# A change to a kernel

A Trainium2 kernel in raw Bass. Each change is traced through the code before it is run; then its result is given, and at the end why.

## The kernel

This version passes the check below. Parts that the changes do not touch are left out, as marked.

~~~python
from contextlib import ExitStack
import numpy as np
import concourse.bass as bass
from concourse import mybir
F32 = mybir.dt.float32
BF16 = mybir.dt.bfloat16
I32 = mybir.dt.int32
ALU = mybir.AluOpType
ACT = mybir.ActivationFunctionType
AX = mybir.AxisListType.X
P = 128
D = 128
SEQS = 8
T = 512
NT = T // P
TILES = SEQS * NT
HEADS = 16
HD = D // HEADS
LATENT = 32
FF = 352
FFC = 3
BLK = 16
EXPERTS = 32
SLOT_TILES = 96
HALF = HEADS // 2
GROUP = 4
STEP_GROUPS = 3
FIRST, ROUND_STEPS, ROUNDS = 6, 4, 2
AFTER = FIRST + ROUND_STEPS * ROUNDS
EXPERT_STEPS = range(FIRST, AFTER)
assert SLOT_TILES == STEP_GROUPS * GROUP * len(EXPERT_STEPS)
LOAD_TILES = SLOT_TILES + STEP_GROUPS * GROUP
EPS = 1e-5
SCALE = float(1.0 / np.sqrt(np.float32(HD)))
Q_PARTS = (0, 0, 0, 1, 1, 2)
K_PARTS = (0, 1, 2, 0, 1, 0)
PRODUCT_ROWS = len(Q_PARTS) * HD
BIAS_ROWS = NT * 2 * 3
MAX_ROW = PRODUCT_ROWS + BIAS_ROWS
ROWS = MAX_ROW + 3
A_ROWS = MAX_ROW
NEG = -1e30
ROUND = 1.5 * 2.0 ** 23
def score_units(layer):
    a, b = [], []
    if layer == 1:
        a = [(i, [2 * p, 2 * p + 1]) for p in range(HALF // 2) for i in range(NT)]
        b = [(kt, [h]) for kt in range(NT) for h in range(HALF)]
    else:
        for i in (3, 2, 1, 0):
            n = {3: 2, 2: 2, 1: 4, 0: 8}[i]
            a += [(i, list(range(h, h + n))) for h in range(0, HALF, n)]
        for kt in range(NT):
            n = {0: 1, 1: 1, 2: 2, 3: 4}[kt]
            b += [(kt, list(range(h, h + n))) for h in range(0, HALF, n)]
    return a, b
STEPS = 2 * SEQS + 2
PV_LAG = 2
def projections(layer):
    return ["C", "Q", "K"] if layer == 0 else ["Q", "K"]
def script(layer, k):
    a, b = score_units(layer)
    out = []
    if k == 0:
        out += [("PJ", p) for p in projections(layer)]
    units_a = list(range(len(a))) if k < 2 * SEQS else []
    units_b = list(range(len(b))) if k >= 2 else []
    side = []
    if 1 <= k <= 2 * SEQS:
        side.append(("MT", 0))
    if k % 2 == 0 and k < 2 * SEQS:
        side.append(("V", 0))
    if layer == 0 and k >= 4 and k % 2 == 0:
        side += [("LS", 0), ("LN", 0)]
    if k % 2 == 0 and k // 2 + 1 < SEQS:
        side += [("PN", p) for p in projections(layer)]
    if k % 2 == 1 and k >= 3:
        side.append(("OT", 0))
    if layer == 0 and k >= 4 and k % 2 == 0:
        side += [("XT", 0), ("LG", 0)]
    if layer == 1 and k in EXPERT_STEPS:
        side += [(what, e) for what in ("EX", "EH", "EY") for e in range(STEP_GROUPS)]
    if layer == 1 and k in (AFTER, AFTER + 1):
        side += [(what, b) for b in range(4 * (k - AFTER), 4 * (k - AFTER) + 4) for what in ("CT", "CB")]
    held = 4 if (k % 2 == 1 and k >= 3 and units_a) else 0
    body_a = units_a[:len(units_a) - held]
    late_a = units_a[len(units_a) - held:]
    done_b = 0
    n_slots = max(len(body_a), 1)
    next_a = 0
    for s in range(n_slots):
        if s < len(body_a) and next_a <= s:
            out.append(("A", body_a[next_a]))
            next_a += 1
        if side and side[0] == ("EH", 1):
            out.append(side.pop(0))
            if next_a < len(body_a):
                out.append(("A", body_a[next_a]))
                next_a += 1
            out.append(side.pop(0))
        upto = len(units_b) * (s + 1) // n_slots
        while done_b < upto:
            out.append(("B", done_b))
            if done_b >= PV_LAG:
                out.append(("PV", done_b - PV_LAG))
            done_b += 1
        if side and side[0] != ("EH", 1) and (s % 2 == 1 or (len(side) > (n_slots - s) // 2 and s)):
            out.append(side.pop(0))
    out += side
    if units_b:
        out += [("PV", m) for m in range(len(units_b) - PV_LAG, len(units_b))]
        out.append(("OC", 0))
    if k % 2 == 1 and k >= 3:
        tail = [("OT", 1), ("ONT", 0), ("WO", 0)]
        if late_a:
            out.append(("A", late_a[0]))
            for n, item in enumerate(tail):
                out += [item, ("A", late_a[n + 1])]
        else:
            out += tail
    if layer == 0 and k == STEPS - 1:
        out += [("LS", 0), ("LN", 0), ("XT", 0), ("LG", 0)]
    if layer == 1 and k < 4:
        routed = []
        for item in out:
            routed.append(item)
            if item[0] == "A" and item[1] % 4 == 3:
                m = 4 * k + item[1] // 4
                routed += [("R", m)] + {5: [("RS", 0), ("RS", 1)], 6: [("RC", 0), ("RC", 1)]}.get(m, [])
        out = routed
    return out
class Counts:
    def __init__(self, per_step):
        self.c = [0]
        for n in per_step:
            self.c.append(self.c[-1] + n)
        self.round = self.c[FIRST + ROUND_STEPS] - self.c[FIRST]
        assert self.c[AFTER] - self.c[FIRST] == ROUNDS * self.round
    def at(self, k, g):
        return self.c[k] + g * self.round if FIRST <= k < FIRST + ROUND_STEPS else self.c[k]
def run_steps(engine, step):
    for k in range(FIRST):
        step(k, 0)
    with engine.Fori(0, ROUNDS) as g:
        for r in range(ROUND_STEPS):
            step(FIRST + r, g)
    for k in range(AFTER, STEPS):
        step(k, 0)
MISC = ("PJ", "PN", "V", "MT", "OT", "ONT", "WO", "EX", "EH", "EY", "XT", "LG", "RS", "RC", "CT", "CB")
class Net:
    def __init__(self, nc, ins, out):
        self.nc, self.ins, self.out = nc, ins, out
        self.ctx = ExitStack()
    def sb(self, name, shape, dt=F32, ctx=None):
        return (ctx or self.ctx).enter_context(self.nc.sbuf_tensor(name, shape, dt))
    def pb(self, name, shape, dt=F32, ctx=None):
        return (ctx or self.ctx).enter_context(self.nc.psum_tensor(name, shape, dt))
    def sem(self, name, ctx=None):
        return (ctx or self.ctx).enter_context(self.nc.semaphore(name))
    def dram(self, name, shape, dt=F32):
        return self.nc.dram_tensor(name, shape, dt, kind="Internal").ap()
def load_constants(n, f):
# ... lines 163 to 190 left out
    A = HEADS + 1
# ... lines 192 to 198 left out
    with ExitStack() as k, nc.Block() as block:
# ... lines 200 to 209 left out
        def _(act):
            act.wait_ge(v, 2)
            act.activation(e[:], neg[:], ACT.Exp).then_inc(a, 1)
            act.wait_ge(v, 3)
            act.activation(e[:], e[:], ACT.Ln).then_inc(a, 1)
# ... lines 215 to 238 left out
        def _(pool):
            for dst, src in ((n.identb, "c_ident"), (n.mask_q, "c_mask_q"), (n.mask_k, "c_mask_k"),
                             (n.dist, "c_dist"), (n.upper, "c_upper")):
                pool.dma_start(dst[:], I[src]).then_inc(n.const_sem, 16)
# ... lines 243 to 252 left out
            def then(ins):
                nonlocal step
                ins.then_inc(v, 1)
                step += 1
                dve.wait_ge(v, step)
# ... lines 258 to 276 left out
MIDS_LOW = (0.25, 0.75, 1.25, 1.75)
def quant_scales(dve, ab, am, sc, rs, half, sem, base):
    dve.tensor_reduce(am, ab, AX, ALU.max).then_inc(sem, 1)
    dve.wait_ge(sem, base + 1)
    dve.tensor_scalar(sc, am, 1.0 / 6.0, 1e-12, ALU.mult, ALU.max).then_inc(sem, 1)
    dve.wait_ge(sem, base + 2)
    dve.tensor_scalar(half, sc, 0.5, None, ALU.mult).then_inc(sem, 1)
    dve.reciprocal(rs, sc).then_inc(sem, 1)
def quant_grid(dve, a, u, t, sem, base):
    quant_grid_first(dve, a, u, t, sem, base)
    quant_grid_middle(dve, a, u, t, sem, base)
    quant_grid_last(dve, a, u, t, sem, base)
def quant_grid_first(dve, a, u, t, sem, base):
    dve.tensor_scalar(u, a, 5.0, 2.0, ALU.is_gt, ALU.mult).then_inc(sem, 1)
    dve.tensor_scalar(t, a, MIDS_LOW[0], None, ALU.is_gt).then_inc(sem, 1)
    dve.wait_ge(sem, base + 1)
    dve.scalar_tensor_tensor(u, a, 3.5, u, ALU.is_gt, ALU.add).then_inc(sem, 1)
    dve.wait_ge(sem, base + 2)
    dve.scalar_tensor_tensor(t, a, MIDS_LOW[1], t, ALU.is_gt, ALU.add).then_inc(sem, 1)
def quant_grid_middle(dve, a, u, t, sem, base):
    dve.wait_ge(sem, base + 3)
    dve.scalar_tensor_tensor(u, a, 2.5, u, ALU.is_gt, ALU.add).then_inc(sem, 1)
    dve.wait_ge(sem, base + 4)
    dve.scalar_tensor_tensor(t, a, MIDS_LOW[2], t, ALU.is_gt, ALU.add).then_inc(sem, 1)
def quant_grid_last(dve, a, u, t, sem, base):
    dve.wait_ge(sem, base + 6)
    dve.scalar_tensor_tensor(t, a, MIDS_LOW[3], t, ALU.is_gt, ALU.add).then_inc(sem, 1)
    dve.wait_ge(sem, base + 7)
    dve.scalar_tensor_tensor(t, u, 2.0, t, ALU.mult, ALU.add).then_inc(sem, 1)
SCALES_INC, GRID_INC = 4, 8
def bc(ap, n):
    return ap.unsqueeze(2).broadcast_to([ap.shape[0], ap.shape[1], n])
def blocks(ap):
    return ap.rearrange("p (m k) -> p m k", k=BLK)
# ... lines 311 to 342 left out
            def _(act):
                act.wait_ge(s, TILES + 7)
                act.activation(sd[:], m2[:], ACT.Sqrt).then_inc(s_sd, 1)
def prepare_ffn_weights(n, c):
    nc, I = n.nc, n.ins
    W = 2 * FFC * D + FF
    n.wguT = n.sb("wguT", [P, 2 * FF], ctx=c)
    n.wdT = n.sb("wdT", [P, FFC, D], ctx=c)
    with ExitStack() as k:
# ... lines 352 to 356 left out
        am, sc, rs, hs = (n.sb(f"w_{x}", [P, W // BLK], ctx=k) for x in ("am", "sc", "rs", "hs"))
# ... lines 358 to 362 left out
        with nc.Block() as block:
            @block.scalar
            def _(act):
                act.activation(ab[:], w[:], ACT.Abs).then_inc(signed, 1)
                act.activation(sg[:], w[:], ACT.Sign).then_inc(signed, 1)
                act.wait_ge(turned, 2)
                act.activation(n.wguT[:, 0:FF], ps[:, 0, 0:FF], ACT.Copy).then_inc(kept, 1)
                act.activation(n.wguT[:, FF:2 * FF], ps[:, 1, 0:FF], ACT.Copy).then_inc(kept, 1)
                act.wait_ge(turned, 3)
                act.activation(n.wdT[:, 0:2, :], ps[:, 2, 0:2 * D].rearrange("p (c d) -> p c d", c=2),
                               ACT.Copy).then_inc(kept, 1)
                act.activation(n.wdT[0:rem, 2, :], ps[0:rem, 2, 2 * D:3 * D], ACT.Copy).then_inc(kept, 1)
                act.wait_ge(kept, 4)
            @block.vector
            def _(dve):
                dve.wait_ge(signed, 1)
                quant_scales(dve, blocks(ab[:]), am[:], sc[:], rs[:], hs[:], scaled, 0)
                dve.wait_ge(normed, 1)
                quant_grid(dve, ab[:], u[:], t[:], gridded, 0)
            @block.gpsimd
            def _(pool):
                pool.wait_ge(scaled, SCALES_INC)
                pool.tensor_tensor(blocks(ab[:]), blocks(ab[:]), bc(rs[:], BLK), ALU.mult).then_inc(normed, 1)
                pool.wait_ge(gridded, GRID_INC)
                pool.tensor_tensor(blocks(t[:]), blocks(t[:]), bc(hs[:], BLK), ALU.mult).then_inc(quantised, 1)
                pool.wait_ge(quantised, 1)
                pool.wait_ge(signed, 2)
                pool.tensor_tensor(t[:], t[:], sg[:], ALU.mult).then_inc(quantised, 1)
# ... lines 391 to 405 left out
    def iteration(it, shift):
        for off, f in stages:
            b = it + off
            if 0 <= b < SEQS:
                f(b + 2 * shift, b % 2)
# ... lines 411 to 417 left out
def ffn(n):
    nc = n.nc
    HW = NT * FF
    with ExitStack() as c:
# ... lines 422 to 441 left out
        S = {x: n.sem("ffn_" + x, c) for x in (
# ... lines 443 to 448 left out
        with nc.Block() as block:
# ... lines 450 to 482 left out
                def s3(b, p):
                    dve.wait_ge(S["x_div"], b + 1)
                    if not (isinstance(b, int) and b < 2):
                        dve.wait_ge(S["xq_turned"], b - 1)
                    quant_grid(dve, buf["xab"][:, p], buf["xu"][:], buf["xt"][:, p], S["x_grid"], GRID_INC * b)
                def s5(b, p):
                    if not (isinstance(b, int) and b < 2):
                        dve.wait_ge(S["h_split"], 2 * (b - 1))
                    multiply(b, p, (0, 1))
                def multiply(b, p, tiles):
                    for i in tiles:
                        dve.wait_ge(S["silu"], NT * b + i + 1)
                        dve.tensor_tensor(buf["hv"][:, p, i * FF:(i + 1) * FF], ps_u[:, i % 2, 0:FF],
                                          silu[:, i % 2, :], ALU.mult).then_inc(S["h_ready"], 1)
                def s6(b, p):
                    dve.wait_ge(S["h_split"], 2 * b + 1)
                    if not (isinstance(b, int) and b < 2):
                        dve.wait_ge(S["h_q"], 2 * (b - 1))
                    quant_scales(dve, blocks(buf["hab"][:, p]), buf["ham"][:], buf["hsc"][:],
                                 buf["hrs"][:, p], buf["hhs"][:, p], S["h_scaled"], SCALES_INC * b)
                def s5_rest(b, p):
                    multiply(b, p, (2, 3))
                def s8(b, p):
                    dve.wait_ge(S["h_div"], b + 1)
                    if not (isinstance(b, int) and b < 2):
                        dve.wait_ge(S["hq_turned"], FFC * (b - 1))
                    quant_grid_first(dve, buf["hab"][:, p], buf["hu"][:], buf["ht"][:, p], S["h_grid"], GRID_INC * b)
                def s8_middle(b, p):
                    quant_grid_middle(dve, buf["hab"][:, p], buf["hu"][:], buf["ht"][:, p], S["h_grid"], GRID_INC * b)
                def s8_last(b, p):
                    quant_grid_last(dve, buf["hab"][:, p], buf["hu"][:], buf["ht"][:, p], S["h_grid"], GRID_INC * b)
                def s10(b, p):
                    dve.wait_ge(S["down"], b + 1)
                    xv = n.x[:, bass.ds(b * NT, NT), :]
                    dve.tensor_tensor(xv, ps_d[:], xv, ALU.add).then_inc(S["added"], 1)
# ... lines 518 to 522 left out
                def a1(b, p):
                    act.wait_ge(S["normed"], NT * b + NT)
                    if not (isinstance(b, int) and b < 2):
                        act.wait_ge(S["x_grid"], GRID_INC * (b - 1))
                        act.wait_ge(S["x_q"], 2 * (b - 1))
                    act.activation(buf["xab"][:, p], buf["xv"][:, p], ACT.Abs).then_inc(S["x_split"], 1)
                    act.activation(buf["xsg"][:, p], buf["xv"][:, p], ACT.Sign).then_inc(S["x_split"], 1)
                def a1_rest(b, p):
                    act.wait_ge(S["xn_turned"], b + 1)
                    if not (isinstance(b, int) and b < 2):
                        act.wait_ge(stored[p], 8 * (b - p))
                    act.activation(xnT[:, p, :], ps_n[:], ACT.Copy).then_inc(S["xn_kept"], 1)
                def a5(b, p):
                    act.wait_ge(S["xq_turned"], b + 1)
                    if not (isinstance(b, int) and b < 1):
                        act.wait_ge(S["gate_up"], NT * b)
                    act.activation(xqT[:], ps_x[:], ACT.Copy).then_inc(S["xq_kept"], 1)
                    for i in range(NT):
                        act.wait_ge(S["gate_up"], NT * b + i + 1)
                        if i >= 2:
                            act.wait_ge(S["h_ready"], NT * b + i - 1)
                        elif not (isinstance(b, int) and b < 1):
                            act.wait_ge(S["h_ready"], NT * b + i - 1)
                        act.activation(silu[:, i % 2, :], ps_g[:, i % 2, 0:FF], ACT.Silu).then_inc(S["silu"], 1)
                def a6(b, p):
                    act.wait_ge(S["h_ready"], NT * b + NT)
                    if not (isinstance(b, int) and b < 2):
                        act.wait_ge(S["h_grid"], GRID_INC * (b - 1))
                        act.wait_ge(S["h_q"], 2 * (b - 1))
                    act.activation(buf["hab"][:, p], buf["hv"][:, p], ACT.Abs).then_inc(S["h_split"], 1)
                    act.activation(buf["hsg"][:, p], buf["hv"][:, p], ACT.Sign).then_inc(S["h_split"], 1)
                def a10(b, p):
                    for q in range(FFC):
                        act.wait_ge(S["hq_turned"], FFC * b + q + 1)
                        if not (isinstance(b, int) and b < 1):
                            act.wait_ge(S["down"], b)
                        r = P if q < 2 else rem
                        act.activation(hqT[0:r, q, :], ps_h[0:r, :], ACT.Copy).then_inc(S["hq_kept"], 1)
                run_ffn_steps(act, [(0, a6), (-1, a10), (2, a1), (2, a1_rest), (1, a5)])
            @block.gpsimd
            def _(pool):
# ... lines 564 to 567 left out
                def divide(w, b, p):
                    pool.wait_ge(S[w + "_scaled"], SCALES_INC * (b + 1))
                    v = blocks(buf[w + "ab"][:, p])
                    pool.tensor_tensor(v, v, bc(buf[w + "rs"][:, p], BLK), ALU.mult).then_inc(S[w + "_div"], 1)
                def scale(w, b, p):
                    pool.wait_ge(S[w + "_grid"], GRID_INC * (b + 1))
                    v = blocks(buf[w + "t"][:, p])
                    pool.tensor_tensor(v, v, bc(buf[w + "hs"][:, p], BLK), ALU.mult).then_inc(S[w + "_q"], 1)
                    pool.wait_ge(S[w + "_q"], 2 * b + 1)
                    pool.wait_ge(S[w + "_split"], 2 * b + 2)
                    pool.tensor_tensor(buf[w + "t"][:, p], buf[w + "t"][:, p], buf[w + "sg"][:, p],
                                       ALU.mult).then_inc(S[w + "_q"], 1)
# ... lines 580 to 583 left out
            def _(pe):
                def p1(b, p):
                    pe.wait_ge(S["normed"], NT * b + NT)
                    if not (isinstance(b, int) and b < 1):
                        pe.wait_ge(S["xn_kept"], b)
                    for i in range(NT):
                        m = pe.transpose(ps_n[:, i * P:(i + 1) * P], buf["xv"][:, p, i * D:(i + 1) * D], n.ident[:])
                    m.then_inc(S["xn_turned"], 1)
                def p5(b, p):
# ... lines 593 to 599 left out
                    for i in range(NT):
# ... lines 601 to 603 left out
                        pe.matmul(ps_u[:, i % 2, 0:FF], xqT[:, i * P:(i + 1) * P], n.wguT[:, FF:2 * FF],
                                  start=True, stop=True).then_inc(S["gate_up"], 1)
                def p10(b, p):
                    pe.wait_ge(S["h_q"], 2 * b + 2)
# ... lines 608 to 625 left out
def allocate_attention_weights(n, c, layer):
    rows = {"q": P, "k": P, "v": P, "o": P, "bv": 1, "bo": 1, "dkv": P, "bq": P, "bqs": P, "bk": P}
    cols = {"dkv": LATENT, "bq": 1, "bqs": 1, "bk": 1}
    n.aw[layer] = {x: n.sb(f"aw{layer}_{x}", [m, cols.get(x, D)], ctx=c)
                   for x, m in rows.items() if (x in ("q", "k", "v", "o") or (x == "dkv") == (layer == 0))}
def load_attention_weights(n, sp, layer):
# ... lines 632 to 643 left out
    for j in range(4):
        for r in range(4):
            loads.append((a["o"][32 * j + HD * r:32 * j + HD * (r + 1), :], wo_v[j, r]))
    for dst, src in loads:
        sp.dma_start(dst, src).then_inc(n.aw_loaded[layer], 16)
    return 16 * len(loads)
def prepare_values(n):
    n.V = n.sb("V", [P, 2, NT, 4, 4, 32])
# ... lines 652 to 654 left out
        def _(dve):
            dve.memset(n.V[:], 0.0).then_inc(zeroed, 1)
            dve.wait_ge(zeroed, 1)
            for r in range(4):
                col = 16 * (1 - r // 2) + r % 2
                for p in range(2):
                    dve.memset(n.V[:, p, :, r, :, col], 1.0).then_inc(ones, 1)
            dve.wait_ge(ones, 8)
def attention(n, layer):
    nc, I = n.nc, n.ins
    with ExitStack() as c:
        L = f"a{layer}_"
        wq, wk, wv, wo, bk, bqs, bv, bo, wdkv = (n.aw[layer].get(x) for x in ("q", "k", "v", "o", "bk", "bqs", "bv", "bo", "dkv"))
        ckv = n.sb(L + "ckv", [LATENT, 2, T], ctx=c) if layer == 0 else None
        Q, K, V = n.Q, n.K, n.V
        xnT = n.sb(L + "xnT", [P, 2, T], ctx=c)
        qkf = n.sb(L + "qkf", [P, 2, T], ctx=c)
        parts = n.sb(L + "parts", [P, 2, 3, T], BF16, ctx=c)
        maxes = n.sb(L + "maxes", [P, 2, NT, HALF], ctx=c)
        nm = n.sb(L + "nm", [HALF, T], ctx=c)
        mparts = n.sb(L + "mparts", [HALF, 2, 3, T], BF16, ctx=c)
        Pt = n.sb(L + "Pt", [P, 4, T], ctx=c)
        Ob = n.sb(L + "Ob", [P, 2, T], ctx=c)
        rden = n.sb(L + "rden", [P, 2, 4 * NT, 2], ctx=c)
        ON = n.sb(L + "ON", [P, NT, D], ctx=c)
        ONT = n.sb(L + "ONT", [P, T], ctx=c)
        psA = n.pb(L + "psA", [P, 2, 2, T], ctx=c)
        psB = n.pb(L + "psB", [P, 2, T], ctx=c)
        psO = n.pb(L + "psO", [P, T], ctx=c)
        psM = n.pb(L + "psM", [P, T], ctx=c)
        scr = n.dram(L + "stack", (2, 2, HEADS, PRODUCT_ROWS, T), BF16)
        a_ready = n.sem(L + "scores_for_max_ready", c)
        a_free = n.sem(L + "maxima_taken", c)
        b_ready = n.sem(L + "scores_for_exp_ready", c)
        p_ready = n.sem(L + "exp_ready", c)
        pv_done = n.sem(L + "pv_done", c)
        misc_ready = n.sem(L + "misc_ready", c)
        misc_free = n.sem(L + "misc_read", c)
# ... lines 693 to 701 left out
        if layer == 0:
            xn1 = n.sb("xn1", [P, NT, D], ctx=c)
            xnT1 = n.sb("xnT1", [P, T], ctx=c)
            stats = n.sb("ln_stats", [P, NT, 6], ctx=c)
            mean, dm, m2, sd, rstd = (n.sb("ln_" + x, [P, NT], ctx=c) for x in ("mean", "dm", "m2", "sd", "rstd"))
            ln_step, sd_ready, xn_ready, xnT1_stored, eyes = (
                n.sem(x, c) for x in ("ln_step", "sd_ready", "xn_ready", "xnT1_stored", "alpha_eyes"))
            bias_rows = n.sem("bias_rows_loaded", c)
            bias_scaled, xn_copied = n.sem("bias_scaled", c), n.sem("xn_copied", c)
        xnT_dram = n.xnT_dram if layer == 0 else n.xnT1_dram
        xn_all = n.slots_flat[:, 0:TILES * D].rearrange("p (t d) -> p t d", d=D)
        units_a, units_b = score_units(layer)
        scripts = [script(layer, k) for k in range(STEPS)]
        def counts(*kinds):
            return Counts([sum(x[0] in kinds for x in scripts[k]) for k in range(STEPS)])
        nA, nB, nM, nO = counts("A"), counts("B"), counts(*MISC), counts("OC")
        nMT = counts("MT")
        nQK = Counts([sum(x[0] in ("PJ", "PN") and x[1] != "C" for x in scripts[k]) for k in range(STEPS)])
        nOT = counts("OT")
        def misc_index(k, g, pos):
            return nM.at(k, g) + sum(x[0] in MISC for x in scripts[k][:pos])
        def loads(hb, g):
            return hb // 4 + 1 + g
        if layer == 1:
            G3 = STEP_GROUPS
            xs = n.slots_flat[:, 0:G3 * GROUP * D].rearrange("p (e t d) -> p e t d", e=G3, t=GROUP)
            wsz = 2 * D + 1
            w0 = G3 * GROUP * D
            ew = n.slots_flat[:, w0:w0 + G3 * GROUP * wsz].rearrange("p (e t h) -> p e t h", e=G3, t=GROUP)
# ... lines 731 to 734 left out
            E = EXPERTS
# ... lines 736 to 740 left out
            CMP = LOAD_TILES // 2
            cmp = work[0:1, 0:CMP * E].rearrange("p (t e) -> p t e", e=E)
            eq = n.sb("r_eq", [P, TILES, E], ctx=c)
# ... lines 744 to 763 left out
        def ln_sequence(k, g):
            return (k - 4) // 2 + 2 * g if k % 2 == 0 else SEQS - 1
        def expert_round(k, g):
            return k - FIRST + 1 + ROUND_STEPS * g
        with nc.Block() as block:
            @block.sync
            def _(sp):
                def load_xnT(b, p):
                    sp.dma_start(xnT[:, p, :], xnT_dram[bass.ds(b, 1)].rearrange("o d t -> d (o t)")
                                 ).then_inc(xnT_loaded[p], 16)
                def write_parts(k, g, p, last):
                    q_done = nQK.at(k, g) + (2 if k == 0 and p == 1 else 0) + 2
                    copies = [(s, r, part) for s, which in enumerate((Q_PARTS, K_PARTS)) for r, part in enumerate(which)]
                    if not last:
                        sp.wait_ge(parts_ready, q_done)
                    for s, r, part in (copies[-1:] if last else copies[:-1]):
                        sp.dma_start(scr[p, s, :, r * HD:(r + 1) * HD, :], parts[:, s, part, :]).then_inc(parts_written, 16)
                    if not last:
                        return
                    sp.wait_ge(parts_written, 16 * 12 * (q_done // 2) if isinstance(q_done, int)
                               else 16 * 12 * (nQK.at(k, 0) // 2 + 1) + 16 * 12 * (nQK.round // 2) * g)
                def write_first(which):
                    sp.wait_ge(parts_ready, which + 1)
                    for r, part in enumerate((Q_PARTS, K_PARTS)[which]):
                        sp.dma_start(scr[0, which, :, r * HD:(r + 1) * HD, :], parts[:, which, part, :]).then_inc(parts_written, 16)
                def load_stack(hb, p):
                    t = hb % 2
                    for s, dst in enumerate((Q, K)):
                        sp.dma_start(dst[0:PRODUCT_ROWS, hb % 4],
                                     scr[p, s, HALF * t:HALF * (t + 1)].rearrange("h r t -> r h t")
                                     ).then_inc(stack_loaded[hb % 4], 16)
                load_xnT(0, 0)
                def load_weights(e, first_tile):
                    for t in range(GROUP):
                        x = sp.value_load(n.tile_expert[0:1, bass.ds(first_tile + t, 1)], min_val=0, max_val=EXPERTS - 1)
                        sp.dma_start(ew[:, e, t, :], I["expert_w"][bass.ds(x, 1)].rearrange("o d h -> d (o h)")
                                     ).then_inc(w_loaded[e], 16)
                def slot_rows(dram, group):
                    return dram.rearrange("(g t p) d -> g p t d", t=GROUP, p=P)[bass.ds(group, 1)].rearrange("o p t d -> p (o t) d")
                def store_x(b0, b1):
                    sp.dma_start(out_v[:, b0 * NT:b1 * NT, :], n.x[:, b0 * NT:b1 * NT, :]).then_inc(out_stored, 16)
                def step(k, g):
# ... lines 806 to 835 left out
                    if k + 2 < 2 * SEQS:
                        if k >= 2:
                            sp.wait_ge(b_ready, nB.at(k, g) + len(units_b))
                        if k % 2 == 0:
                            write_parts(k, g, (k // 2 + 1) % 2, True)
# ... lines 841 to 843 left out
                    if layer == 0 and k >= AFTER:
                        slot = (k - 2) % 4
                        sp.wait_ge(b_ready, nB.at(k, g) + len(units_b))
                        sp.dma_start(Q[PRODUCT_ROWS:MAX_ROW, slot],
                                     n.qrows[HALF * (slot % 2):HALF * (slot % 2 + 1)].rearrange("h r t -> r h t")
# ... lines 849 to 869 left out
            def _(pe):
                def step(k, g):
                    t = k % 2
                    for pos, (what, arg) in enumerate(scripts[k]):
# ... lines 874 to 917 left out
                        elif what in ("RS", "RC"):
                            pe.wait_ge(count_ready, 1)
                            ones = n.ones_b if what == "RS" else n.upper
                            pe.matmul(psM[:], ones[:], count.rearrange("p t e -> p (t e)")[:, arg * T:(arg + 1) * T],
                                      start=True, stop=True).then_inc(misc_ready, 1)
                        elif what == "CT":
                            if arg == 0:
# ... lines 925 to 928 left out
                        elif what == "CB":
                            for i in range(NT):
                                m = pe.matmul(psM[:, i * D:(i + 1) * D], ct[:, i * P:(i + 1) * P], n.b2[:], start=True, stop=True)
                            m.then_inc(misc_ready, 1)
                        elif what == "EX":
# ... lines 934 to 937 left out
                        elif what == "EH":
                            pe.wait_ge(w_loaded[arg], 16 * GROUP * expert_round(k, g))
                            for i in range(GROUP):
                                m = pe.matmul(psM[:, i * P:(i + 1) * P], ew[:, arg, i, 0:D], xT[:, arg, i * P:(i + 1) * P],
                                              start=True, stop=True)
                            m.then_inc(misc_ready, 1)
                        elif what == "EY":
                            for i in range(GROUP):
                                m = pe.matmul(psM[:, i * D:(i + 1) * D], hT[:, arg, i * P:(i + 1) * P], ew[:, arg, i, D:2 * D],
                                              start=True, stop=True)
                            m.then_inc(misc_ready, 1)
                        elif what == "A":
                            i, heads = units_a[arg]
                            u = nA.at(k, g) + arg
                            par = (nA.c[k] + arg) % 2
# ... lines 953 to 957 left out
                            per_bank = T // w
                            for x, h in enumerate(heads):
                                o = psA[:, par, x // per_bank, (x % per_bank) * w:(x % per_bank + 1) * w]
                                pe.matmul(o, Q[0:A_ROWS, k % 4, h, i * P:(i + 1) * P], K[0:A_ROWS, k % 4, h, 0:w],
                                          start=True, stop=False)
                                m = diagonal(pe, o[:, i * P:(i + 1) * P], HALF * t + h, n.mask_q, 2)
                            m.then_inc(a_ready, 1)
                        elif what == "B":
                            kt, heads = units_b[arg]
                            u = nB.at(k, g) + arg
                            slot = (k - 2) % 4
                            if arg == 0:
                                pe.wait_ge(max_loaded[slot], 48 * loads(k - 2, g))
                            if nB.c[k] + arg >= 2:
                                pe.wait_ge(p_ready, u - 1)
                            q0 = 0 if layer == 1 else kt * P
                            w = T - q0
                            for x, h in enumerate(heads):
                                o = psB[:, arg % 2, x * w:(x + 1) * w]
                                pe.matmul(o, K[:, slot, h, kt * P:(kt + 1) * P], Q[:, slot, h, q0:T],
                                          start=True, stop=False)
                                m = diagonal(pe, o[:, kt * P - q0:(kt + 1) * P - q0], HALF * t + h, n.mask_k, 3)
                            m.then_inc(b_ready, 1)
                        elif what == "PV":
                            kt, heads = units_b[arg]
                            u = nB.at(k, g) + arg
                            if arg == 0 and nO.c[k]:
                                pe.wait_ge(o_copied, nO.at(k, g))
                            pe.wait_ge(p_ready, u + 1)
                            q0 = 0 if layer == 1 else kt * P
                            w = T - q0
                            b = (k - 2) // 2
                            for x, h in enumerate(heads):
                                r, j = (HALF * t + h) // 4, h % 4
                                m = pe.matmul(psO[32 * j:32 * (j + 1), q0:T], V[:, b % 2, kt, r, j, :],
                                              Pt[:, (nB.c[k] + arg) % 4, x * w:(x + 1) * w],
                                              start=(kt == 0 and h < 4), stop=(kt == NT - 1 and h >= 4),
                                              skip_group_check=True)
                            m.then_inc(pv_done, 1)
                        elif what == "OT":
                            pe.wait_ge(o_copied, nO.at(k, g) + arg)
                            for i in range(NT):
                                m = pe.transpose(psM[:, i * P:(i + 1) * P], Ob[:, arg, i * P:(i + 1) * P], n.ident[:])
                            m.then_inc(misc_ready, 1)
                        elif what == "ONT":
                            for i in range(NT):
                                m = pe.transpose(psM[:, i * P:(i + 1) * P], ON[:, i, :], n.ident[:])
                            m.then_inc(misc_ready, 1)
                        elif what == "WO":
                            for i in range(NT):
                                o = psM[:, i * D:(i + 1) * D]
                                m = pe.matmul(o, ONT[:, i * P:(i + 1) * P], wo[:], start=True, stop=(layer == 0))
                                if layer == 1:
                                    m = pe.matmul(o, n.ones[:], bo[:], start=False, stop=True)
                            m.then_inc(misc_ready, 1)
                def diagonal(pe, o, head, mask, parts_):
                    if layer == 0:
                        return pe.matmul(o, n.identb[:], mask[:], start=False, stop=True)
                    for s in range(parts_):
                        m = pe.matmul(o, n.alpha_eye[:, head, s, :], n.dist[:], start=False, stop=(s == parts_ - 1))
                    return m
                run_steps(pe, step)
            @block.scalar
            def _(act):
                def project(k, g, pos, b, arg):
                    idx = misc_index(k, g, pos)
                    act.wait_ge(misc_ready, idx + 1)
                    if arg == "C":
                        act.activation(ckv[:, b % 2, :], psM[0:LATENT, :], ACT.Copy).then_inc(misc_free, 1)
                        return
                    s = "QK".index(arg)
                    done = nQK.at(k, g) + (2 if what_is(k, pos) == "PN" and k == 0 else 0)
                    if not (isinstance(done, int) and done == 0):
                        act.wait_ge(parts_ready, done)
                        writes = 96 * done if isinstance(done, int) else 96 * nQK.at(k, 0) + 96 * nQK.round * g
                        act.wait_ge(parts_written, writes)
                    bias, scale = (0.0, 1.0) if layer == 0 else (bk[:], 1.0)
# ... lines 1035 to 1039 left out
                def what_is(k, pos):
                    return scripts[k][pos][0]
                def step(k, g):
                    for pos, (what, arg) in enumerate(scripts[k]):
                        if what in ("PJ", "PN"):
                            project(k, g, pos, 0 if what == "PJ" else k // 2 + 1, arg)
                        elif what == "MT":
                            act.wait_ge(misc_ready, misc_index(k, g, pos) + 1)
                            if k > 1:
                                act.wait_ge(max_ready, nMT.at(k, g))
                            if k > 2:
                                hb = k - 3
                                act.wait_ge(max_loaded[hb % 4], 48 * loads(hb, g))
                            act.activation(nm[:], psM[0:HALF, :], ACT.Copy)
                            act.activation(mparts[:, (k - 1) % 2, 0, :], psM[0:HALF, :], ACT.Copy).then_inc(misc_free, 1)
                        elif what == "B":
                            kt, heads = units_b[arg]
                            u = nB.at(k, g) + arg
                            w = len(heads) * (T if layer == 1 else T - kt * P)
                            act.wait_ge(b_ready, u + 1)
                            if nB.c[k] + arg >= 4:
                                act.wait_ge(pv_done, u - 3)
                            act.activation(Pt[:, (nB.c[k] + arg) % 4, 0:w], psB[:, arg % 2, 0:w], ACT.Exp).then_inc(p_ready, 1)
                        elif what == "OC":
                            act.wait_ge(pv_done, nB.at(k, g) + len(units_b))
                            act.activation(Ob[:, k % 2, :], psO[:], ACT.Copy).then_inc(o_copied, 1)
                        elif what == "LS":
                            b = ln_sequence(k, g)
                            act.wait_ge(ln_step, 12 * b + 11)
                            act.activation(sd[:], m2[:], ACT.Sqrt).then_inc(sd_ready, 1)
                        elif what == "XT":
                            act.wait_ge(misc_ready, misc_index(k, g, pos) + 1)
                            if k > 4:
                                act.wait_ge(xnT1_stored, 16 * ln_sequence(k, g))
                            act.activation(xnT1[:], psM[:], ACT.Copy).then_inc(misc_free, 1)
                        elif what == "R" and arg == 0:
                            act.wait_ge(shifted, 1)
                            act.activation(pr, pr, ACT.Exp).then_inc(acted, 1)
                        elif what == "R" and arg == 6:
                            act.wait_ge(gap_ready, 1)
                            act.activation(small[:, 6, :], small[:, 6, :], ACT.Exp).then_inc(acted, 1)
                        elif what == "CT":
                            if arg == 0:
                                for e in range(STEP_GROUPS):
                                    act.wait_ge(w_loaded[e], 16 * GROUP * (len(EXPERT_STEPS) + 1))
                            act.wait_ge(misc_ready, misc_index(k, g, pos) + 1)
                            act.activation(ct, psM[0:E, :], ACT.Copy).then_inc(misc_free, 1)
# ... lines 1087 to 1101 left out
            def _(dve):
                chained = 0
                def then(ins, sem=None):
                    nonlocal chained
                    if sem is not None:
                        ins.then_inc(sem, 1)
                        dve.wait_ge(sem, 1)
                        return
                    ins.then_inc(chain, 1)
                    chained += 1
                    dve.wait_ge(chain, chained)
                def find_top(top, ix, hot_j, half):
                    ev = n.expert[:].unsqueeze(1).broadcast_to([P, TILES, E])
                    if half == 0:
                        then(dve.tensor_reduce(top, pr, AX, ALU.max))
                        then(dve.tensor_tensor(eq[:], pr, bc(top, E), ALU.is_equal))
                        then(dve.tensor_tensor(eq[:], eq[:], ev, ALU.mult))
                    else:
                        then(dve.tensor_reduce(ix, eq[:], AX, ALU.min))
                        then(dve.tensor_tensor(hot_j, ev, bc(ix, E), ALU.is_equal))
# ... lines 1122 to 1189 left out
                def add_choices(t):
                    dve.wait_ge(gathered[t // 4 % 4], 128 * (t // 16 + 1))
                    for j in range(2):
                        if j:
                            dve.wait_ge(added, 2 * t + 1)
                        dve.scalar_tensor_tensor(n.x[:, t, :], got[:, t % 16, j, :], n.weights[:, j, t:t + 1],
                                                 n.x[:, t, :], ALU.mult, ALU.add).then_inc(added, 1)
                def step(k, g):
                    for pos, (what, arg) in enumerate(scripts[k]):
                        if what == "A":
# ... lines 1200 to 1207 left out
                            dve.tensor_reduce(maxes[:, k % 2, i, heads[0]:heads[0] + len(heads)], src, AX,
                                              ALU.max, negate=True).then_inc(a_free, 1)
                            if layer == 1 and k == AFTER + 1:
                                if arg == 0:
# ... lines 1212 to 1258 left out
                            dve.wait_ge(misc_ready, misc_index(k, g, pos) + 1)
                            xv = n.x[:, arg * NT:(arg + 1) * NT, :]
                            dve.tensor_tensor(xv, psM[:].rearrange("p (i d) -> p i d", d=D), xv, ALU.add).then_inc(misc_free, 1)
                        elif what == "EX":
                            dve.wait_ge(misc_ready, misc_index(k, g, pos) + 1)
                            dve.tensor_copy(xT[:, arg], psM[:]).then_inc(misc_free, 1)
                        elif what == "EY":
                            dve.wait_ge(misc_ready, misc_index(k, g, pos) + 1)
                            dve.tensor_copy(ys[:, arg].rearrange("p t d -> p (t d)"), psM[:]).then_inc(misc_free, 1)
                        elif what == "V":
                            dve.wait_ge(misc_ready, misc_index(k, g, pos) + 1)
                            if k > 2:
                                dve.wait_ge(pv_done, nB.at(k, g))
                            src = psM[:].rearrange("p (i r j d) -> p i r j d", i=NT, r=4, j=4)
                            for r in range(4):
                                m = dve.tensor_copy(V[:, (k // 2) % 2, :, r, :, HD * r:HD * (r + 1)], src[:, :, r])
                            m.then_inc(misc_free, 1)
                        elif what == "OT":
                            dve.wait_ge(misc_ready, misc_index(k, g, pos) + 1)
                            o = psM[:].rearrange("p (m w) -> p m w", w=32)
                            den, val = 16 * (1 - arg), 16 * arg
                            dve.reciprocal(rden[:, arg], o[:, :, den:den + 2]).then_inc(den_ready, 1)
                            dve.wait_ge(den_ready, nOT.at(k, g) + arg + 1)
                            dve.tensor_tensor(
                                ON[:].rearrange("p i (j w) -> p (i j) w", w=32)[:, :, val:val + 16].rearrange(
# ... lines 1284 to 1301 left out
            def _(pool):
                nS = Counts([3 * sum((x[0] in ("PJ", "PN") and x[1] != "C") or x[0] == "MT" for x in scripts[k])
                             for k in range(STEPS)])
                def scatter(t0, t1):
                    for t in range(t0, t1):
                        for j in range(2):
                            pool.indirect_dma_start(
                                out=n.xs_dram, out_offset=bass.IndirectOffsetOnAxis(ap=n.slots[:, j, t:t + 1], axis=0),
                                in_=n.slots_flat[:, t * D:(t + 1) * D], in_offset=None).then_inc(placed, 16)
                def gather(t0):
                    for t in range(t0, t0 + 16):
                        if t >= 16 and t % 4 == 0:
                            pool.wait_ge(added, 2 * (t - 12))
                        for j in range(2):
                            pool.indirect_dma_start(
                                out=got[:, t % 16, j, :], out_offset=None, in_=n.ys_dram,
                                in_offset=bass.IndirectOffsetOnAxis(ap=n.slots[:, j, t:t + 1], axis=0)
                            ).then_inc(gathered[t // 4 % 4], 16)
                def split(f, parts3, base, done):
                    pool.tensor_tensor(f, f, parts3[0], ALU.subtract).then_inc(split_step, 1)
                    pool.wait_ge(split_step, base + 1)
                    pool.tensor_tensor(parts3[1], f, n.zeros[0:f.shape[0], :], ALU.add).then_inc(split_step, 1)
                    pool.wait_ge(split_step, base + 2)
                    pool.tensor_tensor(parts3[2], f, parts3[1], ALU.subtract).then_inc(done, 1)
                def step(k, g):
                    count = 0
                    for pos, (what, arg) in enumerate(scripts[k]):
                        base = (nS.at(k, g) // 3 * 2 if isinstance(nS.at(k, g), int)
                                else nS.at(k, 0) // 3 * 2 + nS.round // 3 * 2 * g)
# ... lines 1331 to 1359 left out
                    elif layer == 1 and k in (AFTER, AFTER + 1):
                        if k == AFTER:
                            for e in range(STEP_GROUPS):
                                pool.wait_ge(ys_stored[e], 16 * len(EXPERT_STEPS))
                                pool.wait_ge(xs_loaded[e], 16 * (len(EXPERT_STEPS) + 1))
                                pool.wait_ge(w_loaded[e], 16 * GROUP * (len(EXPERT_STEPS) + 1))
                        gather(16 * (k - AFTER))
                run_steps(pool, step)
def program(nc, ins, out):
    n = Net(nc, ins, out)
    with n.ctx:
        n.mean = n.sb("mean", [P, TILES])
        n.rstd = n.sb("rstd", [P, TILES])
        with ExitStack() as f:
            load_constants(n, f)
            layernorm_stats(n, 0)
            ffn(n)
        allocate_attention_weights(n, None, 1)
        n.slots_flat = n.sb("slots_flat", [P, STEP_GROUPS * GROUP * (2 * D + 2 * D + 1)])
        n.logits = n.sb("logits", [P, TILES, EXPERTS])
        n.alpha_eye = n.sb("alpha_eye", [P, HEADS, 3, P], BF16)
        n.slots = n.sb("slots", [P, 2, TILES], I32)
        n.weights = n.sb("weights", [P, 2, TILES])
        n.tile_expert = n.sb("tile_expert", [1, LOAD_TILES], I32)
        prepare_values(n)
        attention(n, 0)
        attention(n, 1)
INPUTS = ['L0_attn_x', 'L0_attn_W_DKV', 'L0_attn_W_UK', 'L0_attn_W_UV', 'L0_attn_W_UQ', 'L0_attn_W_O',
# ... lines 1388 to 1394 left out
    for kt in range(NT):
# ... lines 1396 to 1401 left out
    for kt in range(NT):
# ... lines 1403 to 1417 left out
def kernel(**inputs):
# ... lines 1419 to 1424 left out
    a["alpha_all"] = np.tile(a["L1_attn_decay_alpha"], (P, 1))
# ... lines 1426 to 1430 left out
    ins = {k: nc.dram_tensor("in_" + k, v.shape, mybir.dt.from_np(v.dtype), kind="ExternalInput").ap()
           for k, v in a.items()}
    out = nc.dram_tensor("out", (SEQS, T, D), F32, kind="ExternalOutput").ap()
# ... lines 1434 to 1437 left out
~~~

## The check

Each version is built for the chip and then run in the instruction-level simulator with its race detector on. The run must end, and the outputs must be finite and agree with the reference within bounds. A version can fail by a data race, a semaphore race, a deadlock, NaN or inf, wrong values, a read of memory that it has not written, or a refusal by the build. The simulator fills memory that was never written with NaN and refuses most reads of bytes that still belong to an earlier tile. The race detector takes semaphore waits and drains, with what follows from them, as order. Queue order serves between TensorE's matmuls and transposes, except in the row-tile case below; on another engine it does not order a compute instruction's write after an earlier compute instruction's read, whatever the distance. It also counts as data races, when nothing orders them, two engines on one PSUM bank and 32-partition quadrant, reads included; two matmuls from different row tiles of one tiling mode into one bank and quadrant; and two Pool instructions in which different Q7 cores both read or both write the same 16 partitions, the cores being counted from each operand's start partition. A wait on an engine's compute instruction covers its earlier compute instructions. Most reads of SBUF or PSUM bytes last written under another tensor's name are refused, padding included.

## Change 1, to the kernel above

~~~diff
--- before.py
+++ after.py
@@ -56,6 +56,18 @@
     return a, b
 STEPS = 2 * SEQS + 2
 PV_LAG = 2
+RINGS = (8, 4)
+def value_groups(layer):
+    units = score_units(layer)[1]
+    groups, heads = [], 4
+    for m, (kt, hs) in enumerate(units):
+        if heads == 4:
+            groups.append([])
+            heads = 0
+        groups[-1].append(m)
+        heads += len(hs)
+    assert heads == 4
+    return groups
 def projections(layer):
     return ["C", "Q", "K"] if layer == 0 else ["Q", "K"]
 def script(layer, k):
@@ -86,6 +98,8 @@
     body_a = units_a[:len(units_a) - held]
     late_a = units_a[len(units_a) - held:]
     done_b = 0
+    groups = value_groups(layer) if units_b else []
+    due = 0
     n_slots = max(len(body_a), 1)
     next_a = 0
     for s in range(n_slots):
@@ -101,14 +115,15 @@
         upto = len(units_b) * (s + 1) // n_slots
         while done_b < upto:
             out.append(("B", done_b))
-            if done_b >= PV_LAG:
-                out.append(("PV", done_b - PV_LAG))
+            if due < len(groups) and done_b >= groups[due][-1] + PV_LAG:
+                out.append(("PV", due))
+                due += 1
             done_b += 1
         if side and side[0] != ("EH", 1) and (s % 2 == 1 or (len(side) > (n_slots - s) // 2 and s)):
             out.append(side.pop(0))
     out += side
     if units_b:
-        out += [("PV", m) for m in range(len(units_b) - PV_LAG, len(units_b))]
+        out += [("PV", m) for m in range(due, len(groups))]
         out.append(("OC", 0))
     if k % 2 == 1 and k >= 3:
         tail = [("OT", 1), ("ONT", 0), ("WO", 0)]
@@ -673,7 +688,8 @@
         maxes = n.sb(L + "maxes", [P, 2, NT, HALF], ctx=c)
         nm = n.sb(L + "nm", [HALF, T], ctx=c)
         mparts = n.sb(L + "mparts", [HALF, 2, 3, T], BF16, ctx=c)
-        Pt = n.sb(L + "Pt", [P, 4, T], ctx=c)
+        ring = RINGS[layer]
+        Pt = n.sb(L + "Pt", [P, ring, T], ctx=c)
         Ob = n.sb(L + "Ob", [P, 2, T], ctx=c)
         rden = n.sb(L + "rden", [P, 2, 4 * NT, 2], ctx=c)
         ON = n.sb(L + "ON", [P, NT, D], ctx=c)
@@ -711,10 +727,14 @@
         xnT_dram = n.xnT_dram if layer == 0 else n.xnT1_dram
         xn_all = n.slots_flat[:, 0:TILES * D].rearrange("p (t d) -> p t d", d=D)
         units_a, units_b = score_units(layer)
+        groups = value_groups(layer)
+        group_of = [j for j, units in enumerate(groups) for _ in units]
         scripts = [script(layer, k) for k in range(STEPS)]
         def counts(*kinds):
             return Counts([sum(x[0] in kinds for x in scripts[k]) for k in range(STEPS)])
         nA, nB, nM, nO = counts("A"), counts("B"), counts(*MISC), counts("OC")
+        nPV = counts("PV")
+        assert nB.round % ring == 0
         nMT = counts("MT")
         nQK = Counts([sum(x[0] in ("PJ", "PN") and x[1] != "C" for x in scripts[k]) for k in range(STEPS)])
         nOT = counts("OT")
@@ -979,20 +999,20 @@
                                 m = diagonal(pe, o[:, kt * P - q0:(kt + 1) * P - q0], HALF * t + h, n.mask_k, 3)
                             m.then_inc(b_ready, 1)
                         elif what == "PV":
-                            kt, heads = units_b[arg]
-                            u = nB.at(k, g) + arg
                             if arg == 0 and nO.c[k]:
                                 pe.wait_ge(o_copied, nO.at(k, g))
-                            pe.wait_ge(p_ready, u + 1)
-                            q0 = 0 if layer == 1 else kt * P
-                            w = T - q0
+                            pe.wait_ge(p_ready, nB.at(k, g) + groups[arg][-1] + 1)
                             b = (k - 2) // 2
-                            for x, h in enumerate(heads):
-                                r, j = (HALF * t + h) // 4, h % 4
-                                m = pe.matmul(psO[32 * j:32 * (j + 1), q0:T], V[:, b % 2, kt, r, j, :],
-                                              Pt[:, (nB.c[k] + arg) % 4, x * w:(x + 1) * w],
-                                              start=(kt == 0 and h < 4), stop=(kt == NT - 1 and h >= 4),
-                                              skip_group_check=True)
+                            for unit in groups[arg]:
+                                kt, heads = units_b[unit]
+                                q0 = 0 if layer == 1 else kt * P
+                                w = T - q0
+                                for x, h in enumerate(heads):
+                                    r, j = (HALF * t + h) // 4, h % 4
+                                    m = pe.matmul(psO[32 * j:32 * (j + 1), q0:T], V[:, b % 2, kt, r, j, :],
+                                                  Pt[:, (nB.c[k] + unit) % ring, x * w:(x + 1) * w],
+                                                  start=(kt == 0 and h < 4), stop=(kt == NT - 1 and h >= 4),
+                                                  skip_group_check=True)
                             m.then_inc(pv_done, 1)
                         elif what == "OT":
                             pe.wait_ge(o_copied, nO.at(k, g) + arg)
@@ -1057,11 +1077,13 @@
                             u = nB.at(k, g) + arg
                             w = len(heads) * (T if layer == 1 else T - kt * P)
                             act.wait_ge(b_ready, u + 1)
-                            if nB.c[k] + arg >= 4:
-                                act.wait_ge(pv_done, u - 3)
-                            act.activation(Pt[:, (nB.c[k] + arg) % 4, 0:w], psB[:, arg % 2, 0:w], ACT.Exp).then_inc(p_ready, 1)
+                            if nB.c[k] + arg >= ring:
+                                behind = arg - ring
+                                act.wait_ge(pv_done, nPV.at(k, g) + group_of[behind] + 1 -
+                                            (len(groups) if behind < 0 else 0))
+                            act.activation(Pt[:, (nB.c[k] + arg) % ring, 0:w], psB[:, arg % 2, 0:w], ACT.Exp).then_inc(p_ready, 1)
                         elif what == "OC":
-                            act.wait_ge(pv_done, nB.at(k, g) + len(units_b))
+                            act.wait_ge(pv_done, nPV.at(k, g) + len(groups))
                             act.activation(Ob[:, k % 2, :], psO[:], ACT.Copy).then_inc(o_copied, 1)
                         elif what == "LS":
                             b = ln_sequence(k, g)
@@ -1268,7 +1290,7 @@
                         elif what == "V":
                             dve.wait_ge(misc_ready, misc_index(k, g, pos) + 1)
                             if k > 2:
-                                dve.wait_ge(pv_done, nB.at(k, g))
+                                dve.wait_ge(pv_done, nPV.at(k, g))
                             src = psM[:].rearrange("p (i r j d) -> p i r j d", i=NT, r=4, j=4)
                             for r in range(4):
                                 m = dve.tensor_copy(V[:, (k // 2) % 2, :, r, :, HD * r:HD * (r + 1)], src[:, :, r])
~~~

### Trace

1. Hunks in order.
- Module level: `RINGS = (8, 4)` and `value_groups(layer)`, which packs the `units_b` indices into groups of four heads.
- `script`: new `groups` and `due`; a `("PV", j)` item now means group j, emitted once `done_b >= groups[due][-1] + PV_LAG`; the tail emits the groups left over.
- `attention`: `Pt` becomes `[P, ring, T]`; `group_of`, `nPV` and an assert are added.
- PE `PV`: one `p_ready` wait per group, a loop over its units, one `pv_done` increment per group.
- ACT `B`: the slot-reuse wait counts groups. ACT `OC` and DVE `V`: the `pv_done` targets move from `nB` to `nPV`.

2. Groups. Layer 1 has 32 one-head units, so 8 groups of 4: [0..3] to [28..31]. Layer 0 has 8 units at kt 0 and 8 at kt 1 (one head each), 4 at kt 2 (two heads), 2 at kt 3 (four heads), 22 in all. Its groups are [0-3], [4-7], [8-11], [12-15], [16,17], [18,19], [20], [21]. Both lists end with `heads == 4`, so the assert holds. Both layers have 8 PV items a step, so `nPV.round` is 32, and `c[14] - c[6]` is 64 as `Counts` requires.

3. Ring index inside the hardware loop. The slot `(nB.c[k] + arg) % ring` is static, so a round must be a multiple of the ring. Layer 0: 4*22 = 88, and 88 % 8 = 0. Layer 1: 128 % 4 = 0. The assert `nB.round % ring == 0` passes, and ACT and PE use the same formula, with `arg` and `unit` as the same number.

4. Is the reuse wait the right group? `behind = arg - ring`; a negative index into `group_of` counts from the end of the previous step.
- Layer 0, k=2 (`nB.c[2]` = 0): args 0 to 7 do not wait. Arg 8 has behind 0, group 0, target 1. Arg 16 has behind 8, group 2, target 3. Arg 21 has behind 13, group 3, target 4.
- Layer 0, k=3: arg 0 has behind -8, which is unit 14, group 3: 8+3+1-8 = 4. Arg 7 has behind -1, unit 21, group 7: target 8.
- Layer 1, arg 0 of k=3: behind -4, unit 28, group 7, target 8. Arg 31: behind 27, group 6, target nPV+7.
- Loop, k=6 with g=1: the base is `c[6] + 32`, the count after k=9 of the first trip, so the negative case matches.
Every target covers exactly the previous reader of the slot. The increment sits on the group's last matmul `m`, and the page on TensorE says MATMULs complete in program order, so the count covers the group.

5. PE side. `pe.wait_ge(p_ready, nB.at(k, g) + groups[arg][-1] + 1)` covers all of the group's exps, since ACT is the only incrementer shown for that semaphore. Widths: `x * w` runs to at most 512 (4*128, 2*256, 1*384, 1*512), inside a `Pt` slot and equal to what ACT wrote. Matmul order and the start and stop flags are the same sequence as before: kt 0 with h<4 opens each column quadrant of `psO`. The Trainium skill's PSUM page has `first_mm` clear bits over a bank × quadrant, and the starts for j = 0 to 3 fall on four different quadrants, each before its own accumulations. The `o_copied` wait remains ahead of group 0. Accumulation holds.

6. Deadlock in layer 0? PE emits PV0 after B5, PV1 after B9, PV2 after B13, PV3 after B17, PV4 after B19, PV5 after B21, and PV6 and PV7 in the tail. Exp 8 needs PV0, exp 12 PV1, exp 16 PV2, exp 20 PV3; the next step's exps 0 and 1 need PV3, 2 and 3 PV4, 4 and 5 PV5, 6 PV6, 7 PV7. Each PV precedes in PE order the very B that feeds the exp that needs it. No cycle there.

7. Deadlock in layer 1, where ring and group are both 4? Exp 4 needs PV0, yet PV0 follows B5 on PE. B5 waits for `p_ready` u-1 = 4, that is exps 0 to 3, which wait for no PV in this step. PV0 then wants the same 4. B6 wants 5 (exp 4), and PV0 is already issued before B6. The middle repeats it: B9 wants 8, PV1 wants 8, then exp 8 proceeds and B10 wants 9. The last: PV6 after B29, PV7 in the tail, which no exp of the same step needs.

8. The remaining danger is what lies between B(4j+4) and PVj in the script: ACT sits at exp 4j+4, so PE must not need any later ACT item there. Even steps have 16 slots with two Bs each, and B4,B5,PV0 are adjacent in slot 2, as are B8,B9,PV1 in slot 4. No gap.

9. Odd steps from 3 to 15 have 12 slots, ends of `upto` 2,5,8,10,13,16,18,21,24,26,29,32. B4 ends slot 1 and B5 opens slot 2; likewise 12/13, 20/21 and 28/29. Each gap can hold one side item and the next A. For one PSUM-using side item, a wait for its predecessor's release concerns an item before the blocked exp, which ACT or DVE can serve. A waits on older DVE maxima. Two side items in one gap could close a cycle, and the `("EH", 1)` branch inserts two.

10. Side list at k=7: MT, OT0, EX0-2, EH0-2, EY0-2, 11 items. Pops: slot 1 MT, slot 2 OT0 (10 > 5), slot 3 EX0, slot 4 EX1 (8 > 4), slot 5 EX2, slot 6 EH0 (6 > 3). At slot 7 the branch emits EH1, A, EH2 before B18; exps 16 and 17 need only PV3, which stands right after B17 in slot 6, so ACT is not blocked. Slot 7 then pops EY0 after B20, with EH2's release before exp 18. Slot 8 emits no A (`next_a` is 9), so B21 and PV4 follow. Slot 10 pops nothing (1 > 1 is false). The gaps hold MT, EX1, EY0 and nothing: one item at most. At k=15 the CT and CB items also go one per slot, and ACT's copy for the CT at slot 3 precedes the blocked exp 12. At k=16 and 17 there is a single slot, so the Bs and PV0 to PV6 are contiguous. The PE waits at lines 874 to 917 are not shown; the printed order leaves no cycle.

11. `OC` waits for `nPV.at + 8`, all groups, and PV7 stands before OC in the script, so `psO` is read by ACT only after the last matmul. DVE `V` at even k waits for `nPV.at(k)`: the V slot's last readers are steps k-2 and k-1, all counted. The negative adjustment is plain expression arithmetic like the old `u - 3`. Every printed `pv_done` wait is rewritten; lines left out cannot be judged.

12. Space. `Pt` grows from 8 to 16 KiB per partition in layer 0 only; layer 1 keeps 8 KiB. Printed layer 0 attention tensors come to about 56,000 bytes. Printed persistent tensors with Q and K (allocation unseen, taken as 32 KiB each), `n.x` and the weights come to about 145,500. Constants are partly unseen, so the total cannot be formed. The printed sum is about 201,500 of the 212,992 that the Trainium skill's SBUF page leaves after DMA scratch, so some doubt stays open.

13. Weighing: no fault was found. The riskiest access is ACT's exp overwriting a `Pt` slot in layer 1 with ring equal to group; `act.wait_ge(pv_done, nPV.at(k, g) + group_of[behind] + 1 - ...)` orders it, and PV's place right after B(4j+5) keeps it live. The leftover risks are layer 0 space and an unseen wait. The forecast is a pass.

Verdict before the run: it passes the check (chance of passing: 86 in 100).

### Result

The version passed the check. It also gave the right result on a Trainium2 chip.

## Why change 1 passed

A near version was refused by the build:

~~~text
AssertionError: ran out of SBUF while allocating tensor r_eq (dt.float32[128, 32, 32]); need 4096B, have 992B (base=228352, top=229344)
  line 1455, in kernel: program(nc, ins, out)
  line 1407, in program: attention(n, 1)
  line 762, in attention: eq = n.sb("r_eq", [P, TILES, E], ctx=c)
  line 170, in sb: return (ctx or self.ctx).enter_context(self.nc.sbuf_tensor(name, shape, dt))
~~~

From that version to this one:

~~~diff
--- before.py
+++ after.py
@@ -57,5 +57,5 @@
 STEPS = 2 * SEQS + 2
 PV_LAG = 2
-RING = 8
+RINGS = (8, 4)
 def value_groups(layer):
     units = score_units(layer)[1]
@@ -689,5 +689,6 @@
         nm = n.sb(L + "nm", [HALF, T], ctx=c)
         mparts = n.sb(L + "mparts", [HALF, 2, 3, T], BF16, ctx=c)
-        Pt = n.sb(L + "Pt", [P, RING, T], ctx=c)
+        ring = RINGS[layer]
+        Pt = n.sb(L + "Pt", [P, ring, T], ctx=c)
         Ob = n.sb(L + "Ob", [P, 2, T], ctx=c)
         rden = n.sb(L + "rden", [P, 2, 4 * NT, 2], ctx=c)
@@ -734,5 +735,5 @@
         nA, nB, nM, nO = counts("A"), counts("B"), counts(*MISC), counts("OC")
         nPV = counts("PV")
-        assert nB.round % RING == 0
+        assert nB.round % ring == 0
         nMT = counts("MT")
         nQK = Counts([sum(x[0] in ("PJ", "PN") and x[1] != "C" for x in scripts[k]) for k in range(STEPS)])
@@ -1010,5 +1011,5 @@
                                     r, j = (HALF * t + h) // 4, h % 4
                                     m = pe.matmul(psO[32 * j:32 * (j + 1), q0:T], V[:, b % 2, kt, r, j, :],
-                                                  Pt[:, (nB.c[k] + unit) % RING, x * w:(x + 1) * w],
+                                                  Pt[:, (nB.c[k] + unit) % ring, x * w:(x + 1) * w],
                                                   start=(kt == 0 and h < 4), stop=(kt == NT - 1 and h >= 4),
                                                   skip_group_check=True)
@@ -1077,9 +1078,9 @@
                             w = len(heads) * (T if layer == 1 else T - kt * P)
                             act.wait_ge(b_ready, u + 1)
-                            if nB.c[k] + arg >= RING:
-                                behind = arg - RING
+                            if nB.c[k] + arg >= ring:
+                                behind = arg - ring
                                 act.wait_ge(pv_done, nPV.at(k, g) + group_of[behind] + 1 -
                                             (len(groups) if behind < 0 else 0))
-                            act.activation(Pt[:, (nB.c[k] + arg) % RING, 0:w], psB[:, arg % 2, 0:w], ACT.Exp).then_inc(p_ready, 1)
+                            act.activation(Pt[:, (nB.c[k] + arg) % ring, 0:w], psB[:, arg % 2, 0:w], ACT.Exp).then_inc(p_ready, 1)
                         elif what == "OC":
                             act.wait_ge(pv_done, nPV.at(k, g) + len(groups))
~~~

The tightest point is layer 1, where the ring (4) equals the four heads of a value group. The fifth exponential reuses the slot of the first, and `act.wait_ge(pv_done, nPV.at(k, g) + group_of[behind] + 1 - ...)` holds it until the whole group has been read. This stays live because the script emits `("PV", due)` once `done_b >= groups[due][-1] + PV_LAG`. PV0 thus follows B5, which needs `p_ready` 4, while B6, which needs 5, comes after PV0.

The smaller ring is needed for space. With `RING = 8` in both layers, the near version's layer 1 `Pt` takes 8*512*4 = 16,384 bytes per partition. The build stopped in `attention(n, 1)` at `r_eq`, which needs 4096 bytes with 992 left. `RINGS = (8, 4)` with `ring = RINGS[layer]` makes that `Pt` 8,192 bytes, the passing kernel's size. That frees 8,192: 9,184 are then free before `r_eq` and 5,088 after it, for allocations that are left out. Layer 0 allocates no `r_eq` and takes the ring of 8.

The slot-order rule comes from the code, the space limit from the message.

The trace in hindsight. Steps 4, 7, 9 and 10 decided it: each reuse wait names the slot's previous reader, and the walk of the odd steps finds no cycle. Step 8 is false in "Even steps have 16 slots with two Bs each": k=16 has a single slot holding all 32, as step 10 says, and k=0 has no Bs. Step 12 rested on left-out constants and a guessed size for Q and K. Its statement "layer 1 keeps 8 KiB" is the fact that matters, though the trace did not see that a ring of 8 there would overflow. The result settles its open doubt about layer 0 space, and the doubt in step 10 about unseen PE waits for this run.

To carry over. When a consumer is batched over a ring, check that the group's read is issued before any producer input that depends on reusing that group's slots, above all where ring and group are equal. If the ring is enlarged, add up its bytes for each layer separately.
